# A change to a kernel

A Trainium2 kernel in raw Bass. Each change is traced through the code before it is run; then its result is given, and at the end why.

## The inputs

From the reference program:

~~~python
kernel_name = 'mk_gnn_preln_d4_gnn_r8_7a5aea'
~~~

The reference program's inputs, by name, type and shape:

~~~text
x: float32 [6250, 256]
src: int32 [100000]
dst: int32 [100000]
edge_type_16: int32 [100000]
edge_weight: float32 [100000]
edge_weight1: float32 [100000, 1]
L0_gnn_weight: float32 [256, 256]
L0_gnn_hop_logits: float32 [2]
L1_gnn_W_self: float32 [3, 256, 256]
L1_gnn_W_neigh: float32 [3, 256, 256]
L1_gnn_bias: float32 [3, 256]
L2_gnn_W: float32 [256, 256]
L2_gnn_b: float32 [256]
L3_gnn_weight: float32 [16, 256, 256]
L3_gnn_gate_weight: float32 [16, 256, 1]
~~~

## The kernel

This version passes the check below. Parts that the changes do not touch are left out, as marked.

~~~python
import concourse.bass as bass
from concourse import mybir
from contextlib import ExitStack
P = 128
N = 6250
E = 100000
D = 256
RELS = 16
TILES = -(-N // P)
NP = TILES * P
LAST_ROWS = N - (TILES - 1) * P
CHUNKS = -(-E // P)
STEP_TILES = -(-(CHUNKS + TILES) // P)
TAB = STEP_TILES * P
GROUP = 8
LAP = 4
# ... lines 17 to 20 left out
HIST_ROWS = 125
HIST_COLS = E // HIST_ROWS
NO_NODE = 1 << 20
SORT_SLOTS = 32
SORT_LAPS = HIST_COLS // SORT_SLOTS
COL_BLOCKS = -(-HIST_COLS // P)
FIELDS = 3
# ... lines 28 to 35 left out
ds = bass.ds
# ... lines 37 to 39 left out
class Steps:
    def __init__(self, sem, steps):
        self.sem, self.names, self.ahead = sem, [n for n, _ in steps], dict(steps)
    def at(self, name, t):
        return len(self.names) * (t - self.ahead[name] + LEAD) + self.names.index(name) + 1
def walk(eng, steps, do):
    def iteration(it, i, c):
        for n, name in enumerate(steps.names):
            a = steps.ahead[name]
            t = it + a
            if isinstance(t, int) and not 0 <= t < TILES:
                if steps.sem is not None:
                    before = len(steps.names) * (it + LEAD) + n
                    if before:
                        eng.wait_ge(steps.sem, before)
                    eng.sem_inc(steps.sem, 1)
            else:
                do[name](t, i + (c + a) // 2, (c + a) % 2)
    for it in range(-LEAD, 4):
        iteration(it, it // 2, it % 2)
    with eng.Fori(2, TILES // 2 - 2) as i:
        for c in range(2):
            iteration(2 * i + c, i, c)
    for it in range(TILES - 5, TILES + 2):
        iteration(it, it // 2, it % 2)
def over_tiles(eng, body):
    walk(eng, Steps(None, [("body", 0)]), dict(body=body))
def first(t):
    return isinstance(t, int) and t < 2
def gnn(nc, x, src, dst, edge_type, w0, w1, L0_w, L0_hop, L1_ws, L1_wn, L1_b, L2_w, L2_b, L3_w, L3_g, out):
    ctx = ExitStack()
    with ctx:
# ... lines 72 to 83 left out
        tables = [dram(f"table{l}", [NP, D]) for l in range(6)]
# ... lines 85 to 88 left out
        acc = sb("acc", [P, TILES, D])
        keep = sb("keep", [P, TILES, D])
# ... lines 91 to 96 left out
        S_idx = early[:, 0:TAB].bitcast(I32)
        S_key = early[:, TAB:2 * TAB]
        S_w = early[:, 2 * TAB:3 * TAB]
        tile_row = [sb("tile_row", [1, TAB], I32), early[0:1, 3 * TAB:4 * TAB].bitcast(I32)]
        onehot = sb("onehot", [P, 2 * GROUP, P])
        stage = sb("stage", [P, LAP * GROUP], I32)
# ... lines 103 to 117 left out
        nx = [sb(f"nx{b}", [P, D]) for b in range(2)]
        ny = [sb(f"ny{b}", [P, D]) for b in range(2)]
        nh = [sb(f"nh{b}", [P, D]) for b in range(2)]
# ... lines 121 to 123 left out
        nt = [sb(f"nt{b}", [P, D]) for b in range(2)]
# ... lines 125 to 127 left out
        keep_row = keep[:, :, :].rearrange("p a b -> p (a b)")
        acc_row = acc[:, :, :].rearrange("p a b -> p (a b)")
        ring_row = ring[:, :, :].rearrange("p a b -> p (a b)")
        class Room:
            def __init__(self, row):
                self.row, self.at = row, 0
            def take(self, n, dt=F32):
                a = self.row[:, self.at:self.at + n]
                self.at += n
                return a if dt == F32 else a.bitcast(dt)
        cells = STEP_TILES * P
# ... lines 139 to 146 stand in the diff
        thr, tnum = room.take(TILES - 1), room.take(TILES - 1)
        snum = room.take(STEP_TILES)
        step_tile, step_base = room.take(STEP_TILES), room.take(STEP_TILES)
        step_chunk = room.take(STEP_TILES, I32)
        cnt, first_step = room.take(TILES - 1), room.take(TILES - 1)
        cmp = room.take(STEP_TILES * (TILES - 1)).rearrange("p (i t) -> p i t", i=STEP_TILES)
        pad_i = room.take(3 * P, I32).rearrange("p (k e) -> p k e", e=P)
        pad_s = room.take(FIELDS * P).rearrange("p (e f) -> p e f", f=FIELDS)
        tile_i = room.take(P, I32)[0:STEP_TILES, :]
        columns = room.take(HIST_COLS)
        ones = room.take(P)
        before = room.take(HIST_COLS // 2, BF16)
# ... lines 159 to 161 left out
        rank_i = room.take(HIST_COLS, I32)[0:HIST_ROWS, :]
        begin = room.take(TILES + 1)[0:HIST_ROWS, :]
        in_block = room.take(8, BF16)
        hist_src = room.take(HIST_COLS, I32)[0:HIST_ROWS, :]
        hist_w = room.take(HIST_COLS)[0:HIST_ROWS, :]
        hist_lo, hist_hi = (room.take(HIST_COLS)[0:HIST_ROWS, :] for _ in range(2))
        hist_dst = room.take(HIST_COLS, I32)[0:HIST_ROWS, :]
        room = Room(ring_row)
        record = room.take(FIELDS * HIST_COLS)[0:HIST_ROWS, :].rearrange("p (c f) -> p c f", f=FIELDS)
        rec_stage = room.take(FIELDS * SORT_SLOTS)[0:HIST_ROWS, :].rearrange("p (c f) -> p c f", f=FIELDS)
        lo_hot = room.take(GROUP * P, BF16)[0:HIST_ROWS, :].rearrange("p (j e) -> p j e", e=P)
        hi_hot = room.take(GROUP * TILES, BF16)[0:HIST_ROWS, :].rearrange("p (j e) -> p j e", e=TILES)
# ... lines 174 to 179 stand in the diff
        msg = onehot[:, :, :].rearrange("p a b -> p (a b)").rearrange("p (u r d) -> p u r d", u=4, r=2)
        ps_sum = pb("ps_sum", [P, GROUP, D])
        ps_T = pb("ps_T", [P, 2 * D])
        ps_M = pb("ps_M", [P, 2, 2 * D])
# ... lines 184 to 186 left out
        def psem(name):
            if name not in prep:
                prep[name] = sem("p_" + name)
            return prep[name]
# ... lines 191 to 193 left out
        gath = sem("step_rows_gathered")
        weights_in = [sem(f"weights_in{n}") for n in range(5)]
        consts = sem("consts_ready")
        prep_dve = sem("prep_vector")
        prep_pe = sem("prep_tensor")
        tile_out = sem("tile_row_out")
        tile_in = sem("tile_row_in")
# ... lines 201 to 207 left out
        sort_staged = sem("sort_slots_staged")
        sorted_out = [sem(f"sorted_rows_out{h}") for h in range(2)]
# ... lines 210 to 220 left out
        acc_ready = sem("acc_ready")
# ... lines 222 to 228 left out
        class NodeStage:
            def __init__(self, name, kind, vector, scalar, tensor, pool):
                self.name, self.kind = name, kind
                self.v = Steps(sem(name + "_vector"), vector) if vector else None
                self.s = Steps(sem(name + "_scalar"), scalar) if scalar else None
                self.t = Steps(sem(name + "_tensor"), tensor) if tensor else None
                self.p = Steps(sem(name + "_pool"), pool) if pool else None
                self.load = [sem(f"{name}_loaded{b}") for b in range(2)]
                self.store = [sem(f"{name}_stored{b}") for b in range(2)]
# ... lines 238 to 244 stand in the diff
        D_V, D_S = [("sum", 2), ("rest", 1), ("low", 1), ("self", -1)], [("hT", 1), ("relu", 2), ("mid", 1), ("table", -1)]
        D1 = NodeStage("sage1", "D", D_V, D_S, [("prod", 0), ("hT", 2)], [("clear", 2)])
        D2 = NodeStage("sage2", "D", D_V, D_S, [("prod", 0), ("hT", 2)], [("clear", 2)])
        Es = NodeStage("sage3", "E", ln()[0] + ln("sum", "resid")[1], [("scaled", 2), ("std", 3)], None, [("clear", 3)])
        Fs = NodeStage("conv", "F",
                       [("arest", 1), ("alow", 1), ("m0", 0), ("biased", 1), ("leaky", 1), ("resid", 1), ("stats", 1),
                        ("moments", 1), ("m2", 0), ("rstd", 1), ("norm", 1), ("m4", 0), ("rest", 1), ("low", 1),
                        ("m6", 0)],
                       [("aT", 1), ("amid", 1), ("m1", 0), ("std", 1), ("relu", 1), ("m3", 0), ("hT", 1), ("mid", 1),
# ... lines 254 to 257 left out
        def wide(a):
            return a[:, :].rearrange("p (o d) -> p o d", o=1)
        def rows_of(t):
            return LAST_ROWS if isinstance(t, int) and t == TILES - 1 else P
        def node_rows(a, t, n=P):
            return a[ds(t * P, n), :] if not isinstance(t, int) else a[t * P:t * P + n, :]
        TABLE_TILES = [(TILES + 1) // 2, TILES // 2]
        @block.sync
        def _(sp):
# ... lines 267 to 285 left out
            def mat_store(m):
                sp.wait_ge(mat_steps, 4 * m + 4)
                sp.dma_start((splitD[m:m + 1] if isinstance(m, int) else splitD[ds(m, 1)]).rearrange(
                    "o p s c -> (o p) s c"), mat3).then_inc(mat_out, 16)
            def split_weights():
                mat_load(0, 0, 0)
                mat_load(1, 1, 0)
                with sp.Fori(1, MATS // 2) as i:
                    for b in range(2):
                        mat_store(2 * i + b - 2)
# ... lines 296 to 301 stand in the diff
                                 allow_slow_non_contiguous=True).then_inc(loaded, 16)
                else:
                    for h in range(2):
                        sp.wait_ge(sorted_out[h], 16 * (SORT_SLOTS // 2) * SORT_LAPS)
                    sp.wait_ge(psem("step_chunk"), 1)
                    sp.dma_start(last_f, by_srcD.rearrange("(i p e) f -> p i (e f)", p=P, e=P)[:, :, FIELDS * P - 2],
                                 allow_slow_non_contiguous=True).then_inc(loaded, 16)
                sp.wait_ge(psem("tile_i"), k + 1)
                sp.dma_start(tileD[k], tile_i).then_inc(tile_out, 16)
                sp.wait_ge(tile_out, 16 * (k + 1))
# ... lines 312 to 329 stand in the diff
            def load_x(t, i, b):
                n = rows_of(t)
                if not first(t):
                    sp.wait_ge(C.v.sem, C.v.at("resid", t - 2))
                sp.dma_start(nx[b][0:n, :], node_rows(x, t, n)).then_inc(C.load[b], 16)
            def put_x(t, i, b):
                sp.wait_ge(C.v.sem, C.v.at("resid", t))
                sp.dma_start(node_rows(x1D, t), ny[b][:, :]).then_inc(x1_out[b], 16)
            def put_table(t, i, b):
                sp.wait_ge(C.s.sem, C.s.at("table", t))
                sp.dma_start(node_rows(tables[2], t), nt[b][:, :]).then_inc(C.store[b], 16)
            walk_sp([("load", 3), ("x", 2), ("store", -1)], dict(load=load_x, x=put_x, store=put_table))
            for S, tab in ((D1, tables[3]), (D2, tables[4])):
                def body(t, i, b):
                    sp.wait_ge(S.s.sem, S.s.at("table", t))
                    sp.dma_start(node_rows(tab, t), nt[b][:, :]).then_inc(S.store[b], 16)
# ... lines 346 to 349 left out
            def load_x(t, i, b):
                if not first(t):
                    sp.wait_ge(Es.v.sem, Es.v.at("resid", t - 2))
                sp.dma_start(nx[b][:, :], node_rows(x1D, t)).then_inc(Es.load[b], 16)
            def put_table(t, i, b):
                sp.wait_ge(Es.s.sem, Es.s.at("scaled", t))
                sp.dma_start(node_rows(tables[5], t), nt[b][:, :]).then_inc(Es.store[b], 16)
            walk_sp([("load", 3), ("store", 1)], dict(load=load_x, store=put_table))
            dest = rel_table.rearrange("(r n) d -> n r d", r=RELS)
            def body(t, i, b):
                for u in range(RELS // 2):
                    out_by = Fs.s if u % 2 else Fs.v
                    sp.wait_ge(out_by.sem, out_by.at(f"m{u}", t))
                    to = dest[t * P:(t + 1) * P] if isinstance(t, int) else dest[ds(t * P, P)]
                    sp.dma_start(to[:, 2 * u:2 * u + 2, :], msg[:, u % 4]).then_inc(msgs_out[u % 4], 16)
            over_tiles(sp, body)
            def body(t, i, b):
                n = rows_of(t)
                sp.wait_ge(Gs.v.sem, Gs.v.at("sum", t))
                sp.dma_start(node_rows(out, t, n), nt[b][0:n, :]).then_inc(Gs.store[b], 16)
            over_tiles(sp, body)
            for b in range(2):
                sp.wait_ge(Gs.store[b], 16 * TABLE_TILES[b])
        @block.scalar
        def _(act):
# ... lines 375 to 382 left out
            act.dma_start(hist_src, src.rearrange("(p c) -> p c", p=HIST_ROWS)).then_inc(hist_in, 16)
            act.dma_start(hist_dst, dst.rearrange("(p c) -> p c", p=HIST_ROWS)).then_inc(hist_in, 16)
            act.dma_start(hist_w, w0.rearrange("(p c) -> p c", p=HIST_ROWS)).then_inc(hist_in, 16)
# ... lines 386 to 394 left out
            def body(k):
                act.wait_ge(sort_counts, k + 1)
                if not isinstance(k, int):
                    act.wait_ge(sort_ranks, k)
                nc.scalar.copy(in_block[:, 0:COL_BLOCKS], ps_h[:, 0:COL_BLOCKS]).then_inc(sort_blocks, 1)
                act.wait_ge(sort_totals, k + 1)
                if not isinstance(k, int):
                    act.wait_ge(sort_begins, k)
                nc.scalar.activation(begin[:, ds(k + 1, 1)], ps_T[0:HIST_ROWS, 0:1], ACT.Identity,
                                     bias=begin[:, ds(k, 1)]).then_inc(sort_begins, 1)
# ... lines 405 to 421 stand in the diff
            nc.scalar.activation(hop[:, 3:5], hop[:, 3:5], ACT.Exp).then_inc(misc_act, 1)
            def std(S):
                def do(t, i, b):
                    act.wait_ge(S.v.sem, S.v.at("moments", t))
                    nc.scalar.activation(mv[:, b, 2:3], mv[:, b, 1:2], ACT.Sqrt, bias=eps[:, :]).then_inc(S.s.sem, 1)
                return do
            def high(S):
                def do(t, i, b):
                    act.wait_ge(S.t.sem, S.t.at("hT", t))
                    if not first(t):
                        act.wait_ge(S.t.sem, S.t.at("prod", t - 2))
                    nc.scalar.copy(nhT[b][:, 0], TT[b]).then_inc(S.s.sem, 1)
                return do
            def mid(S):
                def do(t, i, b):
                    act.wait_ge(S.v.sem, S.v.at("rest", t))
                    nc.scalar.copy(nhT[b][:, 1], nr[b][:, :, :]).then_inc(S.s.sem, 1)
                return do
            def relu(S, after, source):
                def do(t, i, b):
# ... lines 442 to 449 stand in the diff
                def do(t, i, b):
                    act.wait_ge(S.t.sem, S.t.at("prod", t))
                    if not first(t):
                        act.wait_ge(S.store[b], 16 * i)
                    nc.scalar.copy(nt[b][:, :], ps_sum[:, 2 * b, :]).then_inc(S.s.sem, 1)
                return do
            def stage_indices(table, l):
                with act.Fori(0, LAPS) as i:
                    for k in range(LAP):
                        act.wait_ge(half_sums, 2 * (l * GROUPS + LAP * i + k + 1))
                        nc.scalar.copy(stage[:, GROUP * k:GROUP * (k + 1)],
                                       table[:, ds(GROUP * LAP * i + GROUP * k, GROUP)]).then_inc(staged, 1)
            act.wait_ge(consts, 1)
# ... lines 463 to 469 stand in the diff
            load_weights(2, 3, 4)
            stage_indices(D_idx, 2)
            for l, S in ((3, D1), (4, D2)):
                if l == 3:
                    act.wait_ge(C.t.sem, C.t.at("prod", TILES - 1))
                    load_weights(3, 5, 6)
                else:
                    act.wait_ge(D1.t.sem, D1.t.at("prod", TILES - 1))
                    load_weights(4, 7)
                walk(act, S.s, dict(hT=high(S), relu=relu(S, "sum", ny), mid=mid(S), table=table(S)))
                stage_indices(D_idx, l)
            def scaled(t, i, b):
                act.wait_ge(Es.v.sem, Es.v.at("norm", t))
                if not first(t):
                    act.wait_ge(Es.store[b], 16 * i)
                nc.scalar.activation(nt[b][:, :], nh[b][:, :], ACT.Relu, scale=dinv[:, ds(t, 1)]).then_inc(Es.s.sem, 1)
# ... lines 486 to 492 left out
            def agg(t, i, b):
                if not first(t):
                    act.wait_ge(Fs.t.sem, Fs.t.at("hT", t - 2))
                nc.scalar.activation(wide(nh[b]), acc[:, ds(t, 1), :], ACT.Copy, scale=dinv[:, ds(t, 1)]
                                     ).then_inc(Fs.s.sem, 1)
            def agg_high(t, i, b):
                act.wait_ge(Fs.t.sem, Fs.t.at("aT", t))
                nc.scalar.copy(naT[:, 0], TT[0]).then_inc(Fs.s.sem, 1)
            def agg_mid(t, i, b):
                act.wait_ge(Fs.v.sem, Fs.v.at("arest", t))
                nc.scalar.copy(naT[:, 1], nr[0][:, :, :]).then_inc(Fs.s.sem, 1)
            def relu_h(t, i, b):
                act.wait_ge(Fs.v.sem, Fs.v.at("norm", t))
                nc.scalar.activation(nh[b][:, :], nh[b][:, :], ACT.Relu).then_inc(Fs.s.sem, 1)
            def h_high(t, i, b):
                act.wait_ge(Fs.t.sem, Fs.t.at("hT", t))
                nc.scalar.copy(nhT[b][:, 0], TT[1]).then_inc(Fs.s.sem, 1)
            def h_mid(t, i, b):
                act.wait_ge(Fs.v.sem, Fs.v.at("rest", t))
                nc.scalar.copy(nhT[b][:, 1], nr[1][:, :, :]).then_inc(Fs.s.sem, 1)
# ... lines 513 to 515 left out
            def messages(u):
                def do(t, i, b):
# ... lines 518 to 530 left out
        def _(pool):
# ... lines 532 to 548 left out
            pool.wait_ge(copied, 16 * 14)
            pool.wait_ge(psem("step_chunk"), 1)
            for i in range(STEP_TILES):
                for to, table in ((raw_i[:, 0, i, :], srcD), (raw_i[:, 1, i, :], dstD), (raw_i[:, 2, i, :], typD),
                                  (raw_f[:, 3, i, :], w1D)):
# ... lines 554 to 567 stand in the diff
            for i in range(STEP_TILES):
                nc.gpsimd.indirect_dma_start(
# ... lines 570 to 580 stand in the diff
                with pool.Fori(0, LAPS) as i:
                    for k in range(LAP):
                        pool.wait_ge(staged, l * GROUPS + LAP * i + k + 1)
                        pool.sem_inc(passed, 1)
                        for j in range(GROUP):
                            slot = GROUP * k + j
                            nc.gpsimd.indirect_dma_start(
                                out=ring[:, slot, :], out_offset=None, in_=table,
                                in_offset=bass.IndirectOffsetOnAxis(ap=stage[:, slot:slot + 1], axis=0)
# ... lines 590 to 592 left out
            def clear(S, by, step):
                def do(t, i, b):
                    pool.wait_ge(by.sem, by.at(step, t))
                    nc.gpsimd.tensor_copy(acc[:, ds(t, 1), :], wide(zeros)).then_inc(S.p.sem, 1)
# ... lines 597 to 610 left out
        def _(dve):
            n = [0]
            def step(ins):
                n[0] += 1
                ins.then_inc(prep_dve, 1)
                dve.wait_ge(prep_dve, n[0])
# ... lines 617 to 622 left out
            dve.sem_inc(padded, 1)
# ... lines 624 to 643 left out
            def find_steps(k):
                dve.wait_ge(loaded, 16 * (k + 1))
                if k == 0:
                    step(nc.vector.tensor_copy(last_f, last_i))
                step(nc.vector.memset(cnt, 0.0))
                for i in range(STEP_TILES):
                    step(nc.vector.scalar_tensor_tensor(cnt, thr, last_f[:, i:i + 1], cnt, ALU.is_gt, ALU.add))
                dve.sem_inc(psem("cnt"), 1)
                dve.wait_ge(prep_pe, (STEP_TILES + 2) * k + 1)
                step(nc.vector.tensor_tensor(first_step, ps_h[:, 0:TILES - 1], tnum, ALU.add))
                for i in range(STEP_TILES):
                    step(nc.vector.tensor_scalar(cmp[:, i, :], first_step, snum[:, i:i + 1], None, ALU.is_le))
                step(nc.vector.tensor_reduce(step_tile, cmp, AX.X, ALU.add))
                step(nc.vector.tensor_tensor(step_chunk, snum, step_tile, ALU.subtract))
                step(nc.vector.tensor_scalar(step_base, step_tile, float(P), None, ALU.mult))
                dve.sem_inc(psem("step_chunk"), 1)
                dve.wait_ge(prep_pe, (STEP_TILES + 2) * k + 2)
                if k:
                    dve.wait_ge(tile_out, 16)
                nc.vector.tensor_copy(tile_i, ps_h[0:STEP_TILES, 128:128 + P]).then_inc(psem("tile_i"), 1)
            def turned(k, tables):
                for i in range(STEP_TILES):
                    dve.wait_ge(prep_pe, (STEP_TILES + 2) * k + 3 + i)
                    for q, table in enumerate(tables):
                        ins = nc.vector.tensor_copy(table[:, i * P:(i + 1) * P], ps_M[:, i % 2, q * P:(q + 1) * P])
                    ins.then_inc(psem("turned"), 1)
            find_steps(0)
            dve.sem_inc(psem("sort_start"), 1)
# ... lines 672 to 687 left out
            def body(k, b):
                pick(k, b)
                dve.wait_ge(sort_picks, 2 * k + 2)
                mask(k + 2, b)
# ... lines 692 to 702 left out
            dve.sem_inc(psem("records"), 1)
            def hots_of_columns(v):
                def body(i):
                    if not isinstance(i, int):
                        dve.wait_ge(hist_used, v * (HIST_COLS // GROUP) + i)
                    for j in range(GROUP):
                        c = GROUP * i + j
                        nc.vector.tensor_scalar(lo_hot[:, j, :], iota[0:HIST_ROWS, :], hist_lo[:, ds(c, 1)], None,
                                                ALU.is_equal).then_inc(hist_hots, 1)
                        nc.vector.tensor_scalar(hi_hot[:, j, :], iota[0:HIST_ROWS, 0:TILES], hist_hi[:, ds(c, 1)],
                                                None, ALU.is_equal).then_inc(hist_hots, 1)
# ... lines 714 to 720 left out
            dve.sem_inc(psem("hist_second"), 1)
# ... lines 722 to 727 left out
            dve.sem_inc(psem("deg"), 1)
# ... lines 729 to 744 left out
            with dve.Fori(1, MATS // 2) as i:
# ... lines 746 to 748 left out
            dve.wait_ge(gath, 16 * 4 * STEP_TILES)
            for i in range(STEP_TILES):
                step(nc.vector.tensor_copy(raw_f[:, 0, i, :], raw_i[:, 0, i, :]))
                step(nc.vector.tensor_scalar(raw_f[:, 1, i, :], raw_i[:, 1, i, :], step_base[:, i:i + 1], None,
                                             ALU.subtract))
                step(nc.vector.scalar_tensor_tensor(raw_f[:, 2, i, :], raw_i[:, 2, i, :], float(NP),
# ... lines 755 to 768 stand in the diff
            dve.wait_ge(misc_act, 2)
            small(nc.vector.reciprocal(dinv[:, :], dinv[:, :]))
            small(nc.vector.scalar_tensor_tensor(dinv[:, :], deg_src[:, :], 0.5, dinv[:, :], ALU.is_gt, ALU.mult))
# ... lines 772 to 778 stand in the diff
            def stats(S, source):
                def do(t, i, b):
                    if not first(t):
                        dve.wait_ge(S.v.sem, S.v.at("norm", t - 2))
                    if "resid" in S.v.names:
                        dve.wait_ge(S.v.sem, S.v.at("resid", t))
                    else:
                        dve.wait_ge(S.load[b], 16 * i + 16)
                    dve.sem_inc(passed, 1)
                    nc.vector.bn_stats(st6[:, b, :], source(t, b)).then_inc(S.v.sem, 1)
                return do
            def moments(S):
                def do(t, i, b):
                    dve.wait_ge(S.v.sem, S.v.at("stats", t))
                    dve.sem_inc(passed, 1)
                    nc.vector.bn_aggr(mv[:, b, 0:2], st6[:, b, :]).then_inc(S.v.sem, 1)
                return do
            def rstd(S):
                def do(t, i, b):
                    dve.wait_ge(S.s.sem, S.s.at("std", t))
                    nc.vector.reciprocal(mv[:, b, 3:4], mv[:, b, 2:3]).then_inc(S.v.sem, 1)
                return do
            def norm(S, source, to, free):
                def do(t, i, b):
                    dve.wait_ge(S.v.sem, S.v.at("rstd", t))
                    if not first(t):
                        dve.wait_ge(free[0].sem, free[0].at(free[1], t - 2))
                    nc.vector.tensor_scalar(to(b), source(t, b), mv[:, b, 0:1], mv[:, b, 3:4], ALU.subtract,
                                            ALU.mult).then_inc(S.v.sem, 1)
                return do
            def rest(S):
                def do(t, i, b):
                    dve.wait_ge(S.s.sem, S.s.at("hT", t))
                    nc.vector.tensor_tensor(nr[b][:, :, :], TT[b], nhT[b][:, 0], ALU.subtract).then_inc(S.v.sem, 1)
                return do
            def low(S):
                def do(t, i, b):
                    dve.wait_ge(S.s.sem, S.s.at("mid", t))
                    nc.vector.tensor_tensor(nhT[b][:, 2], nr[b][:, :, :], nhT[b][:, 1], ALU.subtract
                                            ).then_inc(S.v.sem, 1)
                return do
            def own(S, l):
                def do(t, i, b):
                    dve.wait_ge(S.t.sem, S.t.at("prod", t))
                    nc.vector.tensor_tensor(tile(keep, t), ps_M[:, b:b + 1, 0:D], bias[:, l:l + 1, :], ALU.add
                                            ).then_inc(S.v.sem, 1)
                return do
            def table(t, i, b):
                dve.wait_ge(A.t.sem, A.t.at("prod", t))
                if not first(t):
# ... lines 829 to 837 stand in the diff
            def sums(l, key, weight):
                row = tile_row[1 if key is S_key else 0]
                def hot(g, k, used):
                    dve.wait_ge(half_sums, 2 * used)
                    for j in range(GROUP):
                        o, s = onehot[:, GROUP * k + j, :], GROUP * g + j
                        if weight is None:
                            ins = nc.vector.tensor_scalar(o, iota[:, :], key[:, ds(s, 1)], None, ALU.is_equal)
                        else:
                            ins = nc.vector.tensor_scalar(o, iota[:, :], key[:, ds(s, 1)], weight[:, ds(s, 1)],
                                                          ALU.is_equal, ALU.mult)
                        ins.then_inc(hots, 1)
                def group(g, k, last):
# ... lines 851 to 853 left out
                    for h in range(2):
                        dve.wait_ge(half_sums, 2 * (LAP + l * GROUPS + g) + h + 1)
                        for j in range(h * HALF, (h + 1) * HALF):
                            t = dve.snap(tiles_r[j], min_val=0, max_val=TILES - 1)
                            dve.wait_ge(added, GROUP + l * STEPS + GROUP * g + j)
                            a = tile(acc, t)
                            nc.vector.tensor_tensor(a, a, ps_sum[:, j:j + 1, :], ALU.add).then_inc(added, 1)
                hot(0, 0, LAP + l * GROUPS)
                with dve.Fori(0, GROUPS // 2 - 1) as i:
                    group(2 * i, 0, False)
                    group(2 * i + 1, 1, False)
                group(GROUPS - 2, 0, False)
                group(GROUPS - 1, 1, True)
# ... lines 867 to 873 stand in the diff
            nc.vector.memset(acc_row, 0.0).then_inc(acc_ready, 1)
            dve.wait_ge(acc_ready, 2)
            sums(1, S_key, S_w)
            dve.wait_ge(added, GROUP + 2 * STEPS)
            def total(t, i, b):
                if not first(t):
                    dve.wait_ge(x1_out[b], 16 * i)
                    dve.wait_ge(C.v.sem, C.v.at("norm", t - 2))
                nc.vector.tensor_tensor(wide(ny[b]), tile(acc, t), tile(keep, t), ALU.add).then_inc(C.v.sem, 1)
            def resid(t, i, b):
                dve.wait_ge(C.v.sem, C.v.at("sum", t))
                dve.wait_ge(C.load[b], 16 * i + 16)
# ... lines 886 to 892 left out
            for l, S in ((3, D1), (4, D2)):
                dve.wait_ge(added, GROUP + l * STEPS)
                def total(t, i, b):
                    if not first(t):
                        dve.wait_ge(S.s.sem, S.s.at("relu", t - 2))
# ... lines 898 to 908 left out
            def resid(t, i, b):
                dve.wait_ge(Es.v.sem, Es.v.at("sum", t))
                dve.wait_ge(Es.load[b], 16 * i + 16)
                nc.vector.tensor_tensor(tile(keep, t), wide(ny[b]), wide(nx[b]), ALU.add).then_inc(Es.v.sem, 1)
            def kept(t, b):
                return keep[:, ds(t, 1), :].rearrange("p o d -> p (o d)")
            walk(dve, Es.v, dict(sum=total, resid=resid, stats=stats(Es, kept), moments=moments(Es), rstd=rstd(Es),
                                 norm=norm(Es, kept, lambda b: nh[b][:, :], (Es.s, "scaled"))))
            dve.wait_ge(Es.p.sem, Es.p.at("clear", TILES - 1))
            sums(5, S_key, None)
            def agg_rest(t, i, b):
                dve.wait_ge(Fs.s.sem, Fs.s.at("aT", t))
                nc.vector.tensor_tensor(nr[0][:, :, :], TT[0], naT[:, 0], ALU.subtract).then_inc(Fs.v.sem, 1)
            def agg_low(t, i, b):
                dve.wait_ge(Fs.s.sem, Fs.s.at("amid", t))
                nc.vector.tensor_tensor(naT[:, 2], nr[0][:, :, :], naT[:, 1], ALU.subtract).then_inc(Fs.v.sem, 1)
            def biased(t, i, b):
                dve.wait_ge(Fs.t.sem, Fs.t.at("prod", t))
                nc.vector.tensor_tensor(nx[b][:, :], ps_M[:, 0, 0:D], bias[:, 3, :], ALU.add).then_inc(Fs.v.sem, 1)
# ... lines 928 to 931 left out
            def resid(t, i, b):
                dve.wait_ge(Fs.v.sem, Fs.v.at("leaky", t))
                nc.vector.tensor_tensor(tile(keep, t), wide(nx[b]), tile(keep, t), ALU.add).then_inc(Fs.v.sem, 1)
            def h_rest(t, i, b):
                dve.wait_ge(Fs.s.sem, Fs.s.at("hT", t))
                nc.vector.tensor_tensor(nr[1][:, :, :], TT[1], nhT[b][:, 0], ALU.subtract).then_inc(Fs.v.sem, 1)
            def h_low(t, i, b):
                dve.wait_ge(Fs.s.sem, Fs.s.at("mid", t))
                nc.vector.tensor_tensor(nhT[b][:, 2], nr[1][:, :, :], nhT[b][:, 1], ALU.subtract
                                        ).then_inc(Fs.v.sem, 1)
            def messages(u):
                def do(t, i, b):
# ... lines 944 to 952 left out
            walk(dve, Fs.v, dict(arest=agg_rest, alow=agg_low, biased=biased, leaky=leaky, resid=resid,
                                 stats=stats(Fs, kept), moments=moments(Fs), rstd=rstd(Fs),
                                 norm=norm(Fs, kept, lambda b: nh[b][:, :], (Fs.t, "hT")), rest=h_rest, low=h_low,
# ... lines 956 to 961 left out
            def body(t, i, b):
                if not (isinstance(t, int) and t < 2):
                    dve.wait_ge(Gs.store[b], 16 * i)
                nc.vector.scalar_tensor_tensor(wide(nt[b]), tile(acc, t), 0.0, tile(keep, t), ALU.max, ALU.add
                                               ).then_inc(Gs.v.sem, 1)
            walk(dve, Gs.v, dict(sum=body))
        @block.tensor
        def _(pe):
            def find_steps(k):
                pe.wait_ge(psem("cnt"), k + 1)
                nc.tensor.matmul(ps_h[:, 0:TILES - 1], ones[:, :], cnt, start=True, stop=True).then_inc(prep_pe, 1)
                pe.wait_ge(psem("step_chunk"), k + 1)
                nc.tensor.transpose(ps_h[0:STEP_TILES, P:2 * P], step_tile, ident[:, :]).then_inc(prep_pe, 1)
            def turn_rows(k, fields):
                pe.wait_ge(psem("step_rows"), k + 1)
                for i in range(STEP_TILES):
                    if i + k >= 2:
                        pe.wait_ge(psem("turned"), STEP_TILES * k + i - 1)
                    for q, field in enumerate(fields):
                        ins = nc.tensor.transpose(ps_M[:, i % 2, q * P:(q + 1) * P], field(i), ident[:, :])
                    ins.then_inc(prep_pe, 1)
            pe.wait_ge(psem("iota"), 7)
            find_steps(0)
            def body(k, b, first):
                pe.wait_ge(sort_masks, k + 1)
                if not first:
                    pe.wait_ge(sort_blocks, k)
                for i in range(COL_BLOCKS):
                    ins = nc.tensor.matmul(ps_h[:, i:i + 1], masks[b][:, i * P:(i + 1) * P], ones_b[0:HIST_ROWS, :],
                                           start=True, stop=True)
                ins.then_inc(sort_counts, 1)
                if not (isinstance(k, int) and k < 2):
                    pe.wait_ge(sort_picks, 2 * (k - 1))
                to = ps_sum[0:HIST_ROWS, 4 * b:4 * b + 4, :].rearrange("p a b -> p (a b)")
                parts = [(0, 512), (512, HIST_COLS)]
                for lo, hi in parts:
                    nc.tensor.matmul(to[:, lo:hi], before[0:HIST_ROWS, 0:HIST_ROWS], masks[b][:, lo:hi], start=True,
                                     stop=False)
                pe.wait_ge(sort_blocks, k + 1)
                for i in reversed(range(COL_BLOCKS)):
                    block_counts = in_block[:, i:i + 1].to_broadcast([P, HIST_ROWS])
                    for lo, hi in parts:
                        a = max(lo, i * P)
                        if a < hi:
                            ins = nc.tensor.matmul(to[:, a:hi], block_counts, before[:, a - i * P:hi - i * P],
                                                   start=False, stop=(i == 0))
                ins.then_inc(sort_ranks, 1)
                if not first:
                    pe.wait_ge(sort_begins, k)
                for i in range(COL_BLOCKS):
                    ins = nc.tensor.matmul(ps_T[0:HIST_ROWS, 0:1], in_block[:, i:i + 1].to_broadcast([P, HIST_ROWS]),
                                           ones_b[:, :], start=(i == 0), stop=(i == COL_BLOCKS - 1))
                ins.then_inc(sort_totals, 1)
# ... lines 1015 to 1021 left out
            def turn(S):
                def do(t, i, b):
                    pe.wait_ge(S.s.sem, S.s.at("relu", t))
# ... lines 1025 to 1037 left out
            for v in range(2):
# ... lines 1039 to 1042 left out
                pe.wait_ge(psem("hist_clear"), v + 1)
                with pe.Fori(0, HIST_COLS // GROUP) as i:
                    pe.wait_ge(hist_hots, 2 * GROUP * (v * (HIST_COLS // GROUP) + i + 1))
                    for j in range(GROUP):
                        ins = nc.tensor.matmul(ps_T[:, 0:TILES], lo_hot[:, j, :], hi_hot[:, j, :], start=False,
# ... lines 1048 to 1055 stand in the diff
                    pe.wait_ge(A.v.sem, A.v.at("table", t - 2))
                product(ps_M[:, b, 0:D], nhT[b], lambda q, k: W[0][:, q, 0, k, :]).then_inc(A.t.sem, 1)
# ... lines 1058 to 1063 stand in the diff
                    for k in range(LAP):
                        g = LAP * i + k
                        pe.wait_ge(gathered[k], 16 * GROUP * (l * LAPS + i + 1))
                        for h in range(2):
                            pe.wait_ge(hots, l * STEPS + GROUP * g + HALF * (h + 1))
# ... lines 1069 to 1075 left out
            for l, (S, n) in enumerate(((C, 1), (D1, 2), (D2, 3))):
                def prod(t, i, b):
                    pe.wait_ge(S.v.sem, S.v.at("low", t))
                    if not first(t):
                        pe.wait_ge(S.v.sem, S.v.at("self", t - 2))
                        pe.wait_ge(S.s.sem, S.s.at("table", t - 2))
# ... lines 1082 to 1096 left out
            def h_turn(t, i, b):
                pe.wait_ge(Fs.s.sem, Fs.s.at("relu", t))
# ... lines 1099 to 1104 left out
            def messages(u):
                def do(t, i, b):
# ... lines 1107 to 1139 left out
~~~

## The check

Each version is built for the chip and then run in the instruction-level simulator with its race detector on. The run must end, and the outputs must be finite and agree with the reference within bounds. A version can fail by a data race, a semaphore race, a deadlock, NaN or inf, wrong values, a read of memory that it has not written, or a refusal by the build. The simulator fills memory that was never written with NaN and refuses most reads of bytes that still belong to an earlier tile.

## Change 1, to the kernel above

~~~diff
--- before.py
+++ after.py
@@ -139,8 +139,6 @@
         room = Room(keep_row)
         raw_i = room.take(3 * cells, I32).rearrange("p (k i e) -> p k i e", k=3, e=P)
         raw_f = room.take(4 * cells).rearrange("p (k i e) -> p k i e", k=4, e=P)
-        raw_s = room.take(FIELDS * cells).rearrange("p (i e f) -> p i e f", f=FIELDS, e=P)
-        raw_k = room.take(cells).rearrange("p (i e) -> p i e", e=P)
         gate_rest = room.take(2 * RELS).rearrange("p (k r) -> p k r", k=2)
         room = Room(acc_row)
         last_i, last_f = room.take(STEP_TILES, I32), room.take(STEP_TILES)
@@ -174,6 +172,9 @@
         mat = [room.take(2 * D) for b in range(2)]
         mat_rest = room.take(2 * D)
         mat3 = room.take(3 * D, BF16).rearrange("p (s c) -> p s c", s=3)
+        room = Room(ring_row)
+        raw_s = room.take(FIELDS * cells).rearrange("p (i e f) -> p i e f", f=FIELDS, e=P)
+        raw_k = room.take(cells).rearrange("p (i e) -> p i e", e=P)
         ring_b = ring_row.bitcast(BF16).rearrange("p (s r k d) -> p s r k d", s=2, r=RELS, k=2)
         W3 = [ring_b[:, 0], ring_b[:, 1],
               early[:, :].bitcast(BF16).rearrange("p (r k d) -> p r k d", r=RELS, k=2)]
@@ -238,7 +239,7 @@
         def ln(*more):
             return ([("rstd", 2), ("norm", 2)], [(n, 3) for n in more] + [("stats", 3), ("moments", 3)])
         A = NodeStage("in", "A", ln()[0] + [("rest", 1)] + ln()[1] + [("low", 1), ("table", -1)],
-                      [("hT", 1), ("relu", 2), ("mid", 1), ("std", 3)], [("prod", 0), ("hT", 2)], [("keep", 2)])
+                      [("hT", 1), ("relu", 2), ("keep", 2), ("mid", 1), ("std", 3)], [("prod", 0), ("hT", 2)], None)
         C = NodeStage("hop", "C", ln()[0] + [("rest", 1)] + ln("sum", "resid")[1] + [("low", 1), ("self", -1)],
                       [("hT", 1), ("relu", 2), ("mid", 1), ("table", -1), ("std", 3)], [("prod", 0), ("hT", 2)],
                       [("clear", 3)])
@@ -296,6 +297,19 @@
                         mat_load(2 * i + b, b, i)
                 mat_store(MATS - 2)
                 mat_store(MATS - 1)
+            def walk_sp(order, do):
+                walk(sp, Steps(None, order), do)
+            def stage_in():
+                def load_x(t, i, b):
+                    n = rows_of(t)
+                    if not first(t):
+                        sp.wait_ge(A.v.sem, A.v.at("norm", t - 2))
+                    sp.dma_start(nx[b][0:n, :], node_rows(x, t, n)).then_inc(A.load[b], 16)
+                def put_table(t, i, b):
+                    sp.wait_ge(A.v.sem, A.v.at("table", t))
+                    sp.dma_start(node_rows(tables[0], t), nt[b][:, :]).then_inc(A.store[b], 16)
+                sp.wait_ge(consts, 1)
+                walk_sp([("load", 3), ("store", -1)], dict(load=load_x, store=put_table))
             for k in range(2):
                 if k == 0:
                     sp.dma_start(last_i, dstD.rearrange("(i p) e -> p i e", p=P)[:, :, P - 1],
@@ -312,18 +326,7 @@
                 sp.dma_start(tile_row[k][0:1, :], tileD[k].rearrange("(o a) b -> o (a b)", o=1)).then_inc(tile_in, 16)
                 if k == 0:
                     split_weights()
-            def walk_sp(order, do):
-                walk(sp, Steps(None, order), do)
-            def load_x(t, i, b):
-                n = rows_of(t)
-                if not first(t):
-                    sp.wait_ge(A.v.sem, A.v.at("norm", t - 2))
-                sp.dma_start(nx[b][0:n, :], node_rows(x, t, n)).then_inc(A.load[b], 16)
-            def put_table(t, i, b):
-                sp.wait_ge(A.v.sem, A.v.at("table", t))
-                sp.dma_start(node_rows(tables[0], t), nt[b][:, :]).then_inc(A.store[b], 16)
-            sp.wait_ge(consts, 1)
-            walk_sp([("load", 3), ("store", -1)], dict(load=load_x, store=put_table))
+                    stage_in()
             sp.wait_ge(added, GROUP + STEPS)
             sp.dma_start(tables[1].rearrange("(t p) d -> p t d", p=P), acc[:, :, :]).then_inc(table_out[0], 16)
             sp.wait_ge(added, GROUP + 2 * STEPS)
@@ -405,17 +408,6 @@
             body(0)
             with act.Fori(1, TILES) as k:
                 body(k)
-            def body(i):
-                for h in range(2):
-                    if not isinstance(i, int):
-                        act.wait_ge(sorted_out[h], 16 * (SORT_SLOTS // 2) * i)
-                    n, at = SORT_SLOTS // 2, SORT_SLOTS * i + SORT_SLOTS // 2 * h
-                    nc.scalar.copy(stage[0:HIST_ROWS, n * h:n * (h + 1)], rank_i[:, ds(at, n)]).then_inc(sort_staged, 1)
-                    nc.scalar.copy(rec_stage[:, n * h:n * (h + 1), :], record[:, ds(at, n), :]).then_inc(sort_staged, 1)
-            act.wait_ge(psem("records"), 1)
-            body(0)
-            with act.Fori(1, SORT_LAPS) as i:
-                body(i)
             act.wait_ge(psem("deg"), 1)
             nc.scalar.activation(dinv[:, :], dinv[:, :], ACT.Sqrt).then_inc(misc_act, 1)
             act.wait_ge(psem("hop_logits"), 1)
@@ -442,8 +434,6 @@
                     act.wait_ge(S.v.sem, S.v.at(after, t))
                     if not first(t):
                         act.wait_ge(S.t.sem, S.t.at("hT", t - 2))
-                        if S is A:
-                            act.wait_ge(A.p.sem, A.p.at("keep", t - 2))
                     nc.scalar.activation(nh[b][:, :], source[b][:, :], ACT.Relu).then_inc(S.s.sem, 1)
                 return do
             def table(S):
@@ -463,7 +453,11 @@
             act.wait_ge(mat_out, 16 * MATS)
             load_weights(0, 0)
             load_weights(1, 1, 2)
-            walk(act, A.s, dict(hT=high(A), relu=relu(A, "norm", ny), mid=mid(A), std=std(A)))
+            def keep_h(t, i, b):
+                act.wait_ge(A.v.sem, A.v.at("norm", t))
+                nc.scalar.activation(keep[:, ds(t, 1), :], wide(ny[b]), ACT.Relu).then_inc(A.s.sem, 1)
+            walk(act, A.s, dict(hT=high(A), relu=relu(A, "norm", ny), keep=keep_h, mid=mid(A), std=std(A)))
+            act.wait_ge(psem("tables"), 1)
             stage_indices(S_idx, 0)
             stage_indices(S_idx, 1)
             walk(act, C.s, dict(hT=high(C), relu=relu(C, "norm", nh), mid=mid(C), table=table(C), std=std(C)))
@@ -554,14 +548,25 @@
                     nc.gpsimd.indirect_dma_start(
                         out=to, out_offset=None, in_=table,
                         in_offset=bass.IndirectOffsetOnAxis(ap=step_chunk[:, i:i + 1], axis=0)).then_inc(gath, 16)
-            with pool.Fori(0, SORT_LAPS) as i:
+            def body(i):
                 for h in range(2):
+                    if not isinstance(i, int):
+                        pool.wait_ge(sorted_out[h], 16 * (SORT_SLOTS // 2) * i)
+                    n, at = SORT_SLOTS // 2, SORT_SLOTS * i + SORT_SLOTS // 2 * h
+                    nc.gpsimd.tensor_copy(stage[0:HIST_ROWS, n * h:n * (h + 1)], rank_i[:, ds(at, n)]
+                                          ).then_inc(sort_staged, 1)
+                    nc.gpsimd.tensor_copy(rec_stage[:, n * h:n * (h + 1), :], record[:, ds(at, n), :]
+                                          ).then_inc(sort_staged, 1)
                     pool.wait_ge(sort_staged, 4 * i + 2 * h + 2)
                     pool.sem_inc(passed, 1)
                     for j in range(h * SORT_SLOTS // 2, (h + 1) * SORT_SLOTS // 2):
                         nc.gpsimd.indirect_dma_start(
                             out=by_srcD, out_offset=bass.IndirectOffsetOnAxis(ap=stage[0:HIST_ROWS, j:j + 1], axis=0),
                             in_=rec_stage[:, j, :], in_offset=None).then_inc(sorted_out[h], 16)
+            pool.wait_ge(psem("records"), 1)
+            body(0)
+            with pool.Fori(1, SORT_LAPS) as i:
+                body(i)
             for h in range(2):
                 pool.wait_ge(sorted_out[h], 16 * (SORT_SLOTS // 2) * SORT_LAPS)
             pool.wait_ge(psem("step_chunk"), 2)
@@ -570,11 +575,6 @@
                     out=raw_s[:, i, :, :].rearrange("p e f -> p (e f)"), out_offset=None,
                     in_=by_srcD.rearrange("(a b) f -> a (b f)", b=P),
                     in_offset=bass.IndirectOffsetOnAxis(ap=step_chunk[:, i:i + 1], axis=0)).then_inc(gath, 16)
-            def keep_h(t, i, b):
-                pool.wait_ge(A.s.sem, A.s.at("relu", t))
-                nc.gpsimd.tensor_copy(keep[:, ds(t, 1), :], wide(nh[b])).then_inc(A.p.sem, 1)
-            pool.wait_ge(psem("tables"), 1)
-            walk(pool, A.p, dict(keep=keep_h))
             def gathers(table, l, ready):
                 for s, v in ready:
                     pool.wait_ge(s, v)
@@ -755,14 +755,6 @@
                                                     raw_f[:, 0, i, :], ALU.mult, ALU.add))
             dve.sem_inc(psem("step_rows"), 1)
             turned(0, (D_idx, D_key, D_rel, D_w))
-            find_steps(1)
-            dve.wait_ge(gath, 16 * 5 * STEP_TILES)
-            for i in range(STEP_TILES):
-                step(nc.vector.tensor_scalar(raw_k[:, i, :], raw_s[:, i, :, 1], step_base[:, i:i + 1], None,
-                                             ALU.subtract))
-            dve.sem_inc(psem("step_rows"), 1)
-            turned(1, (S_idx, S_key, S_w))
-            dve.wait_ge(psem("turned"), 2 * STEP_TILES)
             small(nc.vector.tensor_tensor(hop[:, 2:3], hop[:, 0:1], hop[:, 1:2], ALU.max))
             small(nc.vector.tensor_scalar(hop[:, 3:5], hop[:, 0:2], hop[:, 2:3], None, ALU.subtract))
             dve.sem_inc(psem("hop_logits"), 1)
@@ -772,7 +764,6 @@
             small(nc.vector.tensor_tensor(hop[:, 5:6], hop[:, 3:4], hop[:, 4:5], ALU.add))
             small(nc.vector.reciprocal(hop[:, 5:6], hop[:, 5:6]))
             small(nc.vector.tensor_scalar(hop[:, 3:5], hop[:, 3:5], hop[:, 5:6], None, ALU.mult))
-            dve.sem_inc(psem("tables"), 1)
             dve.sem_inc(consts, 1)
             def tile(a, t):
                 return a[:, ds(t, 1), :]
@@ -829,9 +820,18 @@
                     dve.wait_ge(A.store[b], 16 * i)
                 nc.vector.tensor_copy(nt[b][:, :], ps_M[:, b, 0:D]).then_inc(A.v.sem, 1)
             walk(dve, A.v, dict(stats=stats(A, lambda t, b: nx[b][:, :]), moments=moments(A), rstd=rstd(A),
-                                norm=norm(A, lambda t, b: nx[b][:, :], lambda b: ny[b][:, :], (A.s, "relu")),
+                                norm=norm(A, lambda t, b: nx[b][:, :], lambda b: ny[b][:, :], (A.s, "keep")),
                                 rest=rest(A), low=low(A), table=table))
-            nc.vector.memset(acc[:, :, :].rearrange("p a b -> p (a b)"), 0.0).then_inc(acc_ready, 1)
+            find_steps(1)
+            dve.wait_ge(gath, 16 * 5 * STEP_TILES)
+            for i in range(STEP_TILES):
+                step(nc.vector.tensor_scalar(raw_k[:, i, :], raw_s[:, i, :, 1], step_base[:, i:i + 1], None,
+                                             ALU.subtract))
+            dve.sem_inc(psem("step_rows"), 1)
+            turned(1, (S_idx, S_key, S_w))
+            dve.wait_ge(psem("turned"), 2 * STEP_TILES)
+            dve.sem_inc(psem("tables"), 1)
+            nc.vector.memset(acc_row, 0.0).then_inc(acc_ready, 1)
             dve.sem_inc(added, GROUP)
             dve.wait_ge(acc_ready, 1)
             tiles_r = [dve.alloc_register(f"step_tile{j}") for j in range(GROUP)]
@@ -867,7 +867,7 @@
             dve.wait_ge(tile_in, 32)
             sums(0, S_key, S_w)
             dve.wait_ge(added, GROUP + STEPS)
-            dve.wait_ge(A.p.sem, A.p.at("keep", TILES - 1))
+            dve.wait_ge(A.s.sem, A.s.at("keep", TILES - 1))
             small(nc.vector.scalar_tensor_tensor(keep_row, acc_row, hop[:, 3:4], keep_row, ALU.mult, ALU.add))
             small(nc.vector.tensor_scalar(S_w, S_w, hop[:, 4:5], None, ALU.mult))
             dve.wait_ge(table_out[0], 16)
@@ -1048,8 +1048,6 @@
                                                stop=False, skip_group_check=True)
                     ins.then_inc(hist_used, 1)
             turn_rows(0, [lambda i, q=q: raw_f[:, q, i, :] for q in range(4)])
-            find_steps(1)
-            turn_rows(1, [lambda i: raw_s[:, i, :, 0], lambda i: raw_k[:, i, :], lambda i: raw_s[:, i, :, 2]])
             def prod(t, i, b):
                 pe.wait_ge(A.v.sem, A.v.at("low", t))
                 if not first(t):
@@ -1058,6 +1056,8 @@
             pe.wait_ge(consts, 1)
             pe.wait_ge(weights_in[0], 16)
             walk(pe, A.t, dict(prod=prod, hT=turn(A)))
+            find_steps(1)
+            turn_rows(1, [lambda i: raw_s[:, i, :, 0], lambda i: raw_k[:, i, :], lambda i: raw_s[:, i, :, 2]])
             pe.sem_inc(half_sums, 2 * LAP)
             def sums(l):
                 with pe.Fori(0, LAPS) as i:
~~~

### Trace

1. Diff, hunk by hunk:
   - `raw_s`, `raw_k` leave the `keep_row` room.
   - They reappear in a fresh `Room(ring_row)` at offset 0.
   - Stage `A` gets a scalar step `keep` and loses its pool part.
   - SP: `walk_sp` and `stage_in` are defined before the `k` loop, and `stage_in()` runs inside `k == 0`.
   - ACT: the sort staging body goes, `relu` loses its `A.p` wait, `keep_h` arrives, and `psem("tables")` is waited on.
   - Pool: takes over the staging copies into `stage` and `rec_stage`, and loses `keep_h`.
   - DVE: `find_steps(1)`, the `raw_k` steps, `turned(1)` and `tables` move behind the `A` walk and ahead of the `acc_row` memset. `norm` is freed by `keep`.
   - DVE: the final `keep` wait is now on `A.s`.
   - PE: `find_steps(1)` and `turn_rows(1)` follow the `A` walk.

2. Ring space. CHUNKS = 782, TILES = 49, STEP_TILES = ceil(831/128) = 7, cells = 896. `raw_s` takes words 0..2687 and `raw_k` 2688..3583. The older ring room holds `record` 0..2399, `rec_stage` 2400..2495, `lo_hot` 2496..3519, `hi_hot` 3520..3911, and `mat` from 3912. The overlap covers `record`, `rec_stage`, `lo_hot` and part of `hi_hot`, but not `mat`.

3. Can the `raw_s` gathers hit live `record` or `rec_stage` bytes? Pool waits `sorted_out[h]` for all laps before them, 16·16·25 = 6400 per half, so the scatters and the copies feeding them are finished. `lo_hot` and `hi_hot`: pool also waits `psem("step_chunk")` at 2. DVE gives that in `find_steps(1)`, after `turned(0)` waited `prep_pe` 9. PE issues its increment to 9 after the histogram matmuls, and they complete in order. Closed.

4. Can ring gathers for layer 0 overwrite `raw_s` too early? They wait `staged`, which ACT raises after `act.wait_ge(psem("tables"), 1)`. DVE raises `tables` after `turned` reached 14, which follows all PE transposes of `raw_s` and `raw_k`. Ordered.

5. `keep` is now written during `A`. `raw_i` and `raw_f` fill words 0..6271 of `keep_row`. ACT has waited `consts`, raised after `turned(0)`, hence after PE read `raw_f` (`prep_pe` 9). `gate_rest` has its users in left-out lines, so nothing is concluded there. `raw_s` is no longer in `keep_row`.

6. `ny` reuse: at t=2, `norm` waits `A.s.at("keep", 0)`. The list has `relu` before `keep`, both ahead by 2, so `relu` of tile 0 completed first. `nh` reuse still waits for PE `hT` of t-2; the removed pool wait protected a reader that is gone. Closed.

7. Pool staging. Lap 0, h=0 makes two increments and waits 2; h=1 waits 4. Lap 1 first waits `sorted_out[0]` at 256, then `sort_staged` 6. Lap 24, h=1 waits 100 = 25·4. Operands are SBUF, legal for GpSimd, and the completion wait precedes each indirect DMA. ACT's later writes of `stage` follow `tables`, which follows the pool waits through `gath`.

8. Is there a deadlock? SP enters `stage_in` and waits `consts`. DVE reaches `consts` from `turned(0)` and the hop work, needing nothing of k=1. After 49 tiles SP goes to k=1 and fills `loaded` to 32; DVE then computes `cnt`. PE has finished `A` and answers with `prep_pe` 10 and 11, then 12..18. Pool sees `step_chunk` 2 and brings `gath` to 560 = 16·35. No cycle.

9. PSUM. `turn_rows(1)` with i=0 writes `ps_M[:, 0]` without a `turned` wait. The last `A` table copy of tile 48 reads that bank. PE waits `step_rows` at 2, which DVE raises after later DVE instructions of `find_steps(1)` have completed; the DVE queue is strict FIFO. That bank is safe.

10. The `acc` room. It starts with `room = Room(acc_row)` and contains `last_f`, `cnt`, `cmp` and `tile_i = room.take(P, I32)[0:STEP_TILES, :]`. The moved tail now stands just before `nc.vector.memset(acc_row, 0.0)`. Have all readers of these bytes finished? `step_chunk` is read by pool DMAs, covered by `gath` 560. `last_f` is written by a DMA covered by `loaded` 32.

11. `tile_i` has another reader. SP issues `sp.dma_start(tileD[k], tile_i).then_inc(tile_out, 16)` after `psem("tile_i")` reaches 2. For k=1 its completion is `tile_out` 32. DVE's only wait on that semaphore is `if k: dve.wait_ge(tile_out, 16)`, which covers the k=0 DMA and sits before the tile_i copy itself. After the copy DVE waits `gath` 560, `prep_dve`, `prep_pe` 12..18 and `turned` 14, then issues the memset.

12. Could another chain carry `tile_out` 32? Only SP waits for it, and afterwards it loads `tile_row[1]`, raising `tile_in` to 32. DVE waits `tile_in` 32 only after the memset, right before `sums(0, ...)`. The pool gathers wait on `sorted_out` and `step_chunk`; PE waits `cnt`, `step_chunk`, `step_rows` and `turned`. None passes through the second `tile_out`.

13. What ordered it before? SP finished k=1 with `sp.wait_ge(tile_out, 32)` and only then loaded the `A` tiles; DVE's `A` walk waited `A.load`, and the memset followed. Moving `stage_in()` into k=0 makes every `A.load` precede the k=1 DMA, so that chain vanished.

14. The DMA read of `tile_i` and the DVE memset touch the same words on partitions 0..6 and nothing orders them. In time the DMA would probably win, since seven `raw_k` steps and the gathers come between, so values may stay right; the Trainium skill's DMA engines page makes the completion semaphore the only ordering a kernel author has, and it is not waited here.

15. Forecast: counts and placements hold and no hang appears. The one fault is the unordered write-after-read on `tile_i` by the `acc_row` memset. A race detector working from semaphores should report it before any value is compared; the remaining doubt is whether actual timing hides it.

Verdict before the run: it fails with a data race (chance of passing: 12 in 100).

### Result

The version failed with a data race.

~~~text
RaceCondition: Single-core race (core 0)
WRITE(acc) without proper synchronization with prior op READ(acc) that updates tile_row_out to 32, but this WRITE only waited on tile_row_out >= 16. The prior op is SDMA packets on HWDGE queue of SP (qSPDynamicHW) engines 0,1,2,3,4,5,6 (#164 on engine 0).
Prior Instruction I-238 :  SP DMACopy wait:S[p_tile_i]>=2 out=[dt.int32@tileD1_set:[[128, 7], [1, 128]]] in=[dt.int32@acc_set+1338:[[12544, 7], [1, 128]]] queue=qSPDynamicHW mode=Copy oob_is_err=True cce_op=AluOpType.bypass single_packet=False ant_dge_precooked=True  update:S[tile_row_out]+=16
Current Instruction I-5723 : DVE Memset out=[dt.float32@acc_set:[[12544, 128], [1, 12544]]] mode=Const constant=0  update:S[acc_ready]++1
~~~

## Trying a fix

Step 11 found it: I-238 is SP's `tileD[k]` store reading `tile_i` for k=1 and taking `tile_row_out` to 32; I-5723 is the `acc_row` memset, ordered only to 16. DVE must wait for 32 before that memset; after find_steps(1) the turning work can still overlap the store.

~~~diff
--- before.py
+++ after.py
@@ -832,4 +832,5 @@
             dve.wait_ge(psem("turned"), 2 * STEP_TILES)
             dve.sem_inc(psem("tables"), 1)
+            dve.wait_ge(tile_out, 32)
             nc.vector.memset(acc_row, 0.0).then_inc(acc_ready, 1)
             dve.sem_inc(added, GROUP)
~~~

Two stores raise `tile_out` by 16 each, so 32 means that both reads of `tile_i` have ended. The second store needs `tile_i` at 2, which DVE raises in `find_steps(1)` ahead of the new wait, so no cycle forms. No space is added. The remaining risk is a fault after the memset that this stop hid, likeliest in the reuse of `ring` or in the left-out `ready` list of the gathers; the printed waits order the ring bytes. Chance of passing: 86 in 100.

The patched version passed the check.

The run confirms that the wait for 32 orders the memset after the second read of `tile_i`; the patched version was not run on a chip. This cures the fault: the wait names the count of that very store and nothing more. Only the overlap of the memset with the store is given up, which was the race itself; `stage_in()` stays early.

## Why change 1 failed

The code and the message give the rule, and the Trainium skill's DMA page agrees: an engine's write to the source of an earlier DMA must be ordered after that DMA's read, as a wait that descends from that DMA's full completion count orders it. Before the change, `A`'s loads came after SP's second wait, and DVE's `S.load` waits in `stats` carried that order on. A chip has the same race: a late DMA would store zeros for step tiles. How often the DMA would be that late is not shown.

The trace in hindsight. The forecast was right. Steps 10 to 13 decided it and hold: they place `tile_i` in the `acc` room, find only `tile_out` 16 waited on DVE, and name the lost route through `A.load`. The result settles step 15's doubt: the detector reported the pair.

Recounts agree: `raw_s` and `raw_k` end at word 3583, `mat` starts at 3912, `sorted_out` reaches 6400 per half, `sort_staged` 100, `prep_pe` 9 and then 18, `gath` 560.

Step 5 left `gate_rest` open because its users are left out. Step 14's "the DMA would probably win" is a timing guess that the result does not test. The patched version supports step 8's finding of no cycle in the simulator.

To carry over. When work is moved ahead of a DMA's completion wait, list what that wait used to order on other engines. Check each engine's later write to the bytes that the DMA reads, and each use of the bytes that it writes, for a wait that descends from that DMA's full count. Here the write was a memset over the whole aliased room.
